# A change to a kernel

A Trainium2 kernel in raw Bass. Each change is traced through the code before it is run; then its result is given, and at the end why.

## The inputs

From the reference program:

~~~python
kernel_name = 'mk_macaron_d1_jaxref_r4_58db85'
~~~

The reference program's inputs, by name, type and shape:

~~~text
L0_attn_hidden_states: float32 [2, 1024, 512]
L0_attn_W_in: float32 [8512, 512]
L0_attn_conv_w: float32 [4352, 1, 4]
L0_attn_conv_b: float32 [4352]
L0_attn_dt_bias: float32 [64]
L0_attn_A_log: float32 [64]
L0_attn_D_param: float32 [64]
L0_attn_norm_w: float32 [4096]
L0_attn_W_out: float32 [512, 4096]
L0_ffn_router_w: float32 [8, 512]
L0_ffn_wg: float32 [8, 512, 256]
L0_ffn_wu: float32 [8, 512, 256]
L0_ffn_wd: float32 [8, 256, 512]
L0_ffn_sg_w: float32 [512, 256]
L0_ffn_sg_b: float32 [256]
L0_ffn_su_w: float32 [512, 256]
L0_ffn_su_b: float32 [256]
L0_ffn_sd_w: float32 [256, 512]
L0_ffn_sd_b: float32 [512]
~~~

## The kernel

This version passes the check below. Parts that the changes do not touch are left out, as marked.

~~~python
from contextlib import ExitStack
import concourse.bass as bass
from concourse import mybir
F32 = mybir.dt.float32
F32R = mybir.dt.float32r
BF16 = mybir.dt.bfloat16
I32 = mybir.dt.int32
ALU = mybir.AluOpType
ACT = mybir.ActivationFunctionType
AX = mybir.AxisListType
P = 128
D = 512
KT = D // P
BLK = 512
# ... lines 15 to 31 left out
def link(eng, sem, base=0):
# ... lines 33 to 39 left out
    def __init__(self, nc, ctx, sem, tiles, x_tile, xt_hi, xt_lo, ident, psum, xn=None):
        self.tiles, self.blocks = tiles, tiles // TPB
        self.x_tile, self.xt_hi, self.xt_lo, self.ident, self.psum = x_tile, xt_hi, xt_lo, ident, psum
        def sb(name, shape):
            return ctx.enter_context(nc.sbuf_tensor(f"{sem.phase}_{name}", shape, F32))
# ... lines 45 to 93 left out
    def high(self, eng, call, tiles):
        for t in tiles:
            eng.wait_ge(self.s_tr, call * self.tiles + t + 1)
            eng.activation(self.xt_hi[:, :, t * P:(t + 1) * P], self.psum(t), ACT.Copy).then_inc(self.s_hi, 1)
    def transposes(self, eng, call, tiles):
        T = self.tiles
# ... lines 100 to 118 left out
def ffn_phase(nc, phase, x, hidden, w, out, slots_in, slots_out, sem):
    E, _, I = w["wg"].shape
    IT = I // P
    T = x.shape[1]
    NB = T // TPB
# ... lines 124 to 132 left out
    XS, YS, GROUP, GROUPS = 3, 2, 4, 4
# ... lines 134 to 137 left out
        def sb(name, shape, dt=F32):
            return ctx.enter_context(nc.sbuf_tensor(f"{phase}_{name}", shape, dt))
        def ps(name, shape):
            return ctx.enter_context(nc.psum_tensor(f"{phase}_{name}", shape, F32))
# ... lines 142 to 147 left out
        xs = sb("xs", [P, XS, D])
# ... lines 149 to 167 left out
        best, first, weight = sb("best", [P, 2, T]), sb("first", [P, 2, T]), sb("weight", [P, 2, T])
# ... lines 169 to 172 left out
        slot_f, slot, ordered = sb("slot_f", [P, 2, T]), sb("slot", [P, 2, T], I32), sb("ordered", [P, 2, T], I32)
# ... lines 174 to 196 left out
        s_acc, s_y = sem("acc"), sem("y")
# ... lines 198 to 411 left out
            def round_out(t):
                act.wait_ge(s_raw_out, 16 * t + 16)
                act.activation(out_hi[:, t, :, :], raw_out[:, :, :], ACT.Copy).then_inc(s_round, 1)
# ... lines 415 to 556 left out
            def combine(n):
                dve.wait_ge(s_got[n % GROUPS], 16 * GROUP * (n // GROUPS + 1))
                for i in range(GROUP):
                    at = n * GROUP + i
                    k, t = at // T, at % T
                    if k == 1:
                        dve.wait_ge(s_comb, t + 1)
                    if t >= HALF or t < FIRST - HALF or (k == 1 and summed_first(t)):
                        dve.wait_ge(s_acc, acc_no(t))
                    dve.scalar_tensor_tensor(x[:, t, :], landing(at), share[:, k, t:t + 1], x[:, t, :],
                                             ALU.mult, ALU.add).then_inc(s_comb, 1)
# ... lines 568 to 849 left out
def mamba_phase(nc, phase, x, batches, w, spent):
    DI, _ = w["out_t"].shape
    HEADS = w["dt_bias"].shape[0]
    HD = DI // HEADS
    N = P
    T = x.shape[1] // batches
    NB = T // TPB
    CT = 2
    GC = CT * P
    GH = GC // HD
    G = DI // GC
    CPB = TPB
    UNITS = G * NB
    TAPS = w["conv_w"].shape[2]
    HALO = TAPS - 1
# ... lines 865 to 869 left out
    with ctx:
        sem = Sems(nc, ctx, phase)
        def sb(name, shape, dt=F32):
            return ctx.enter_context(nc.sbuf_tensor(f"{phase}_{name}", shape, dt))
        def ps(name, shape):
            return ctx.enter_context(nc.psum_tensor(f"{phase}_{name}", shape, F32))
# ... lines 876 to 881 left out
        skip = sb("skip", [P, DI // P])
# ... lines 883 to 889 left out
        bc = sb("bc", [P, 2, T * P])
# ... lines 891 to 893 left out
        cum = sb("cum", [P, T, HEADS])
        to_end = sb("to_end", [P, T, HEADS])
# ... lines 896 to 899 left out
        cum_g, exp_last_g, to_end_g = (sb(n, [P, T, GH]) for n in ("cum_g", "exp_last_g", "to_end_g"))
        cum_l = sb("cum_l", [P, 2, GH, 2 * P])
        state, decayed = sb("state", [P, GH, HD]), sb("decayed", [P, GH, HD])
        halo = sb("halo", [P, CT, HALO])
        xs = sb("xs", [P, 2, CT, BLK])
# ... lines 905 to 934 stand in the diff
        s_raw_x, s_raw_z, s_raw_out = sem("raw_x"), sem("raw_z"), sem("raw_out")
        s_split_x, s_split_z, s_split_out = sem("split_x"), sem("split_z"), sem("split_out")
        s_dtt, s_dtt_copy = sem("dtt"), sem("dtt_copy")
        s_dt, s_arg, s_u, s_soft, s_cum, s_cumc = (sem("dt"), sem("arg"), sem("u"), sem("soft"), sem("cum"),
                                                   sem("cumc"))
# ... lines 940 to 947 stand in the diff
                                                    sem("xdt"), sem("mix"))
        s_car, s_y, s_state, s_acc = sem("car"), sem("y"), sem("state"), sem("acc")
        s_xend, s_decayed, s_sqs, s_staged = sem("xend"), sem("decayed"), sem("sqs"), sem("staged")
        s_relu = sem("relu")
        s_round_x, s_round_z, s_round_out = sem("round_x"), sem("round_z"), sem("round_out")
# ... lines 953 to 955 left out
        cum_rows, exp_rows = (nc.dram_tensor(f"{phase}_{n}_rows", [batches, HEADS, T * P], F32).ap()
                              for n in ("cum", "exp"))
        s_var, s_vara, s_root, s_fin, s_add = (sem("var"), sem("vara"), sem("root"), sem("fin"),
                                               sem("add"))
        lns = LayerNorm(nc, ctx, sem, T, None, xt_hi, xt_lo, ident[:, :], None, xn=xs[:, 0, :, :])
# ... lines 961 to 976 left out
        def conv_base(k, gi):
            return gi * PAIR + (k * (G + 1) + 1) * PAIR
        def conv_end(k, gi, b, ct):
            return conv_base(k, gi) + ((ct + 1) * HALO if b == 0 else CT * HALO + (ct + 1) * 2 * HALO)
# ... lines 981 to 986 stand in the diff
            spent.clear(sp)
            in_t = w["in_t"].rearrange("(k p) c -> p k c", p=P)
            def load_in(stream, x0, z_steps, z0, n=GC):
# ... lines 990 to 992 left out
                sp.dma_start(raw_x[:, :, :], in_t[:, :, bass.ds(x0, GC)]).then_inc(s_raw_x, 16)
                sp.dma_start(raw_z[:, :, 0:n], in_t[:, :, bass.ds(z0, n)]).then_inc(s_raw_z, 16)
            def load_out(n, gi):
                if not isinstance(n, int) or n > 0:
# ... lines 997 to 1013 stand in the diff
                                 ).then_inc(s_rise[j], 16)
            for k in range(batches):
                sx, sz = k * (G + 1), k * (4 * G + 2)
                if k == 0:
                    load_in(sx, B0, sz, DT0, HEADS)
                    for rows, src in ((tap_rows, w["conv_w"].rearrange("(j p) a k -> j (p a k)", p=P)),
# ... lines 1020 to 1024 left out
                        sp.dma_start(rows, src).then_inc(s_small, 16)
# ... lines 1026 to 1028 left out
                sp.dma_start(cum_rows[k], cum_t).then_inc(s_stored, 16)
                sp.wait_ge(s_stored, k * 32 + 16)
                for j in range(2):
                    load_cum(k, 0, 0, j, first=True)
                sp.wait_ge(s_cumtc, k * 4 + 4)
                sp.dma_start(exp_rows[k], exp_t).then_inc(s_stored, 16)
# ... lines 1035 to 1055 stand in the diff
        def _(pool):
            build_identity(pool, ident[:, :], s_const, 0)
# ... lines 1058 to 1064 left out
            def low(hi, lo, raw, rounded, n, done):
                pool.wait_ge(rounded, n)
                pool.tensor_tensor(lo, raw, hi.bitcast(F32), ALU.subtract).then_inc(done, 2)
# ... lines 1068 to 1088 left out
            def add_squares(U, b, ct, first=False):
                pool.wait_ge(s_sq, U * CT + ct + 1)
                if not first:
                    pool.wait_ge(s_sqs, U * CT + ct)
                c = slice(b * BLK, (b + 1) * BLK)
                pool.tensor_tensor(square_sum[:, c], square_sum[:, c], zs[:, b, ct, :], ALU.add).then_inc(s_sqs, 1)
            def decay_x(k, gi, b, j, first=False):
# ... lines 1096 to 1120 stand in the diff
                def next_z(ct):
                    if b == 1 and not last_group:
                        low_z(k, gi, ct)
                def this_out(ct):
                    if b == 1:
                        low_out(k, gi, ct)
                def clear(c):
                    if first:
                        n = T // CPB
                        if k > 0:
                            pool.wait_ge(s_add, (k - 1) * T + (c + 1) * n)
# ... lines 1132 to 1169 stand in the diff
            for k in range(batches):
                if k == 0:
# ... lines 1172 to 1181 left out
                    pool.wait_ge(s_var, k)
                pool.memset(square_sum[:, :], 0.0).then_inc(s_clear, 1)
# ... lines 1184 to 1193 stand in the diff
                slot(k, G - 1, 0, last_group=True)
                slot(k, G - 1, 1, last=True, last_group=True)
            last_squares(batches - 1)
        @block.scalar
        def _(act):
            def first_tap(k, gi, b, ct, dst, tile, first=False):
                U, V = unit(k, gi, b)
                act.wait_ge(s_px, V * CT + ct + 1)
                if b == 0:
                    if not first:
                        act.wait_ge(s_conv, conv_end(k, gi - 1, 1, ct))
                    act.activation(halo[:, ct, :], p_proj[:, ct, BLK - HALO:BLK], ACT.Copy)
                act.activation(dst, p_proj[:, ct, :], ACT.Identity, bias=conv_bias[:, bass.ds(tile, 1)],
                               scale=taps[:, bass.ds(tile, 1), HALO]).then_inc(s_xraw, 1)
# ... lines 1208 to 1214 stand in the diff
            def silu_x(k, gi, parity, ct):
                act.wait_ge(s_conv, conv_end(k, gi, parity, ct))
                act.activation(xs[:, parity, ct, :], xs[:, parity, ct, :], ACT.Silu).then_inc(s_xs, 1)
            def silu_z(U, parity, ct, young=False):
                act.wait_ge(s_pz, U * CT + ct + 1)
# ... lines 1220 to 1225 left out
            def high(U, gi, b, ct, second=False):
                act.wait_ge(s_g, U * CT + ct + 1)
                if not second:
                    act.wait_ge(s_pout, U * TPB)
                act.activation(g_hi[:, ct, :], zs[:, b, ct, :], ACT.Copy,
                               scale=norm_w[:, bass.ds(gi * CT + ct, 1)]).then_inc(s_ghi, 1)
            def round_x(k, gi, V, ct):
                act.wait_ge(s_px, V * CT + CT + ct + 1)
                act.wait_ge(s_raw_x, gi * 16 + (k * (G + 1) + 3) * 16)
                act.activation(in_hi[:, ct, :, :], raw_x[:, :, ct * P:(ct + 1) * P], ACT.Copy).then_inc(s_round_x, 1)
# ... lines 1236 to 1240 left out
            def round_out(k, gi, U, ct, second):
                if ct == 0 and not second:
                    act.wait_ge(s_pout, U * TPB - TPB)
                act.wait_ge(s_raw_out, gi * 16 + (k * G * 16 + 16))
                act.activation(out_hi[:, ct, :], raw_out[:, ct, :], ACT.Copy).then_inc(s_round_out, 1)
# ... lines 1246 to 1248 left out
            def exponents(k, gi, b, c, young=False):
                U, _ = unit(k, gi, b)
                if c % 2 == 0:
                    act.wait_ge(s_cuml[c // 2], U * 16 + 16)
# ... lines 1253 to 1265 stand in the diff
            def first_round(k, bc=False, z=False, x=False):
                n = (k * (G + 1) + 1) * 16
                if bc:
                    if k > 0:
                        act.wait_ge(s_pz, k * UNITS * CT)
                        act.wait_ge(s_px, k * CONVS * CT)
                    act.wait_ge(s_raw_z, n)
                    act.activation(in_hi[:, CT, :, 0:HEADS], raw_z[:, :, 0:HEADS], ACT.Copy).then_inc(s_round_first, 1)
# ... lines 1274 to 1283 left out
                if x:
                    act.wait_ge(s_raw_x, n + 16)
                    for ct in range(CT):
                        act.wait_ge(s_px, (k * CONVS + NB - 1) * CT + ct + 1)
                        act.activation(in_hi[:, ct, :, :], raw_x[:, :, ct * P:(ct + 1) * P],
                                       ACT.Copy).then_inc(s_round_first, 1)
            def slot(k, gi, b, first=False, second=False, last=False, last_group=False):
                U, V = unit(k, gi, b)
                gn, bn = (gi, 1) if b == 0 else (gi + 1, 0)
                gp = gi if b == 1 else gi - 1
                more = last and k + 1 < batches
# ... lines 1295 to 1317 stand in the diff
                    lns.high(act, k + 1, range(T - 2))
                    dt_copy(k + 1, 0)
                    lns.high(act, k + 1, range(T - 2, T))
# ... lines 1321 to 1325 left out
                if not last:
                    for ct in range(CT):
                        silu_x(k, gn, bn, ct)
                    silu_z(U + 1, 1 - b, 0, first)
# ... lines 1330 to 1337 stand in the diff
            def vectors():
                act.wait_ge(s_turned, 1)
# ... lines 1340 to 1424 left out
        def _(dve):
            def conv_step(k, gi, b, ct, tile, dst, i):
                U, V = unit(k, gi, b)
# ... lines 1428 to 1431 left out
                if i == 1:
                    dve.wait_ge(s_xraw, V * CT + ct + 1)
                else:
                    dve.wait_ge(s_conv, n + per * (i - 2) + 1)
                dve.scalar_tensor_tensor(dst[:, i:BLK], p_proj[:, ct, 0:BLK - i], tap[:, 0, j:j + 1], dst[:, i:BLK],
                                         ALU.mult, ALU.add).then_inc(s_conv, 1)
                if b == 1:
                    if i > 1:
                        dve.wait_ge(s_conv, n + per * (i - 1))
                    dve.scalar_tensor_tensor(dst[:, 0:i], halo[:, ct, HALO - i:HALO], tap[:, 0, j:j + 1], dst[:, 0:i],
                                             ALU.mult, ALU.add).then_inc(s_conv, 1)
            def conv_x(k, gi, b, ct, steps):
                for i in steps:
# ... lines 1445 to 1452 stand in the diff
                for ct in range(CT):
                    dve.wait_ge(s_ghi, U * CT + ct + 1)
                    dve.scalar_tensor_tensor(g_lo[:, ct, :], zs[:, b, ct, :], norm_w[:, bass.ds(gi * CT + ct, 1)],
                                             g_hi[:, ct, :].bitcast(F32), ALU.mult, ALU.subtract).then_inc(s_glo, 1)
            def accumulate(U, b, t):
                dve.wait_ge(s_pout, U * TPB + t + 1)
# ... lines 1459 to 1482 stand in the diff
                                  p_tr[:, :].rearrange("p (c h d) -> p c h d", c=2, h=GH),
                                  dt[:, c:c + 2, heads].unsqueeze(3).broadcast_to([P, 2, GH, HD]),
                                  ALU.mult).then_inc(s_xdt, 1)
            def slot(k, gi, b, first=False, second=False, last=False, group0=False, nearly=False):
                U, V = unit(k, gi, b)
                more = last and k + 1 < batches
# ... lines 1489 to 1517 stand in the diff
                        conv_x(k, gn, bn, ct, steps)
                def add_out(t):
                    if not first:
                        accumulate(U - 1, bp, t)
                def next_stats(n):
                    if nearly and k + 1 < batches:
                        layer_norm_of(k + 1)
                        lns.stats(dve, k + 1, n)
                def next_rows(*tiles):
                    if more:
                        for t in tiles:
                            if t % TPB == 0:
                                lns.scale(dve, k + 1, t // TPB)
                            lns.rows(dve, k + 1, t)
                            if t >= 2:
# ... lines 1533 to 1572 stand in the diff
                for t in range(2 if last else 0, CPB):
                    add_out(t)
                    if more:
                        lns.low(dve, k + 1, T - CPB + t)
# ... lines 1577 to 1580 left out
            def mean_square(k):
                dve.wait_ge(s_var, k + 1)
                dve.tensor_scalar(var[:, :], p_var.rearrange("p (t a) -> p t a", a=2)[:, :, 0],
                                  1.0 / DI, RMS_EPS, ALU.mult, ALU.add).then_inc(s_vara, 1)
# ... lines 1585 to 1587 left out
            def finish(k, tiles):
                for t in tiles:
                    dve.scalar_tensor_tensor(x[:, k * T + t, :], total[:, t, :], rstd[:, t:t + 1],
                                             x[:, k * T + t, :], ALU.mult, ALU.add).then_inc(s_add, 1)
            layer_norm_of(0)
            lns.stats(dve, 0, 0)
            for k in range(batches):
# ... lines 1595 to 1666 left out
                def mask(j):
                    dve.wait_ge(s_score, k * 2 + j + 1)
                    dve.tensor_tensor(scores[:, 4 * j:4 * j + 4, :], p_out[:, j, :].rearrange("p (t l) -> p t l", t=4),
                                      causal[:, :].unsqueeze(1).broadcast_to([P, 4, P]),
                                      ALU.mult)
                conv_x(k, 0, 0, 0, range(1, TAPS))
# ... lines 1673 to 1679 stand in the diff
                    last_rstd(k - 1)
                    finish(k - 1, range(1))
# ... lines 1682 to 1701 left out
        def _(pe):
            def project(bank, piece, b):
                c = slice(b * BLK, (b + 1) * BLK)
                for kk in range(KT):
                    pe.matmul(bank, in_hi[:, piece, kk, :], xt_lo[:, kk, c], start=(kk == 0), stop=False)
                    pe.matmul(bank, in_hi[:, piece, kk, :], xt_hi[:, kk, c], start=False, stop=False)
                    last = pe.matmul(bank, in_lo[:, piece, kk, :], xt_hi[:, kk, c], start=False,
# ... lines 1709 to 1725 left out
            def project_out(k, gi, b, tiles, young=False):
                U, _ = unit(k, gi, b)
                for t in tiles:
# ... lines 1729 to 1735 left out
                    for ct in range(CT):
                        pe.matmul(p_out[:, t % 2, :], g_hi[:, ct, c], out_lo[:, ct, :], start=(ct == 0), stop=False)
                        pe.matmul(p_out[:, t % 2, :], g_hi[:, ct, c], out_hi[:, ct, :], start=False, stop=False)
                        last = pe.matmul(p_out[:, t % 2, :], g_lo[:, ct, c], out_hi[:, ct, :], start=False,
                                         stop=(ct == CT - 1))
                    last.then_inc(s_pout, 1)
            def rows(k, gi, b, j, first=False):
                U, V = unit(k, gi, b)
                if j == 0:
                    pe.wait_ge(s_xs, V * CT + CT - first)
                if not (first and j == 0):
                    pe.wait_ge(s_xdt, U * 2 + j)
                for c in range(2):
                    for ct in range(CT):
                        s = (2 * j + c) * P
                        mm = pe.transpose(p_tr[:, c * GC + ct * P:c * GC + (ct + 1) * P],
                                          xs[:, b, ct, s:s + P], ident[:, :])
                mm.then_inc(s_xtr, 1)
            def dt_columns(k, b):
                pe.wait_ge(lns.s_lo, k * T + (b + 1) * TPB)
# ... lines 1756 to 1762 stand in the diff
                        mm = pe.matmul(p_dt_t[b], ww[:, CT, kk, 0:HEADS], a[:, kk, c],
                                       start=(kk == 0 and j == 0), stop=(kk == KT - 1 and j == 2))
                mm.then_inc(s_dtt, 1)
            def slot(k, gi, b, first=False, second=False, last=False):
# ... lines 1767 to 1816 stand in the diff
                        dt_columns(k + 1, 0)
                    project_out(k, gp, bp, (2,))
# ... lines 1819 to 1827 left out
            def mean_square(k):
                pe.wait_ge(s_sqs, (k + 1) * UNITS * CT)
                pe.wait_ge(s_acc, (k + 1) * UNITS * TPB)
                for t in range(T):
                    mm = pe.matmul(p_var[:, 2 * t:2 * t + 2], square_sum[:, t * P:(t + 1) * P], ones[:, :],
# ... lines 1833 to 1924 left out
    batches, length, _ = hidden.shape
# ... lines 1926 to 1932 left out
        sem = KeptSems(nc, ctx)
# ... lines 1934 to 1939 left out
def kernel(**inputs):
# ... lines 1941 to 1945 left out
    def give(name, a):
        arrays[name] = np.ascontiguousarray(a)
        return nc.dram_tensor(name, arrays[name].shape, mybir.dt.from_np(arrays[name].dtype),
# ... lines 1949 to 1959 left out
~~~

## The check

Each version is built for the chip and then run in the instruction-level simulator with its race detector on. The run must end, and the outputs must be finite and agree with the reference within bounds. A version can fail by a data race, a semaphore race, a deadlock, NaN or inf, wrong values, a read of memory that it has not written, or a refusal by the build. The simulator fills memory that was never written with NaN and refuses most reads of bytes that still belong to an earlier tile.

## Change 1, to the kernel above

~~~diff
--- before.py
+++ after.py
@@ -905,30 +905,31 @@
         zs = sb("zs", [P, 2, CT, BLK])
         xdt = sb("xdt", [P, CPB, GH, HD])
         xend = sb("xend", [P, CPB, GH, HD])
-        mix = sb("mix", [P, 2, GH, P])
-        carry = sb("carry", [P, 2, CT, P])
+        mix = sb("mix", [P, CPB, GH, P])
+        carry = sb("carry", [P, CT, BLK])
         rise = sb("rise", [P, 2, CT, 2 * P])
         g_hi, g_lo = sb("g_hi", [P, CT, BLK], F32R), sb("g_lo", [P, CT, BLK], F32R)
-        soft_t, soft_m = sb("soft_t", [HEADS, T * P]), sb("soft_m", [P, T * HEADS])
+        soft_m = sb("soft_m", [P, T * HEADS])
         exp_t = xdt[0:HEADS, :, :, :].rearrange("p c h d -> p (c h d)")
-        cum_t = mix[0:HEADS, :, :, :].rearrange("p a h l -> p (a h l)")
+        cum_t = mix[0:HEADS, 0:2, :, :].rearrange("p a h l -> p (a h l)")
         work = [scores[:, 0:T // 2, :].rearrange("p t l -> p (t l)"), b_rows[:, 0:T // 2, :].rearrange("p t n -> p (t n)"),
                 soft_m[:, :]]
         spare = soft_m[:, 0:1]
-        dt_t = soft_t[:, :]
+        dt_t = mix[0:HEADS, 2:4, :, :].rearrange("p a h l -> p (a h l)")
         staged = total[0:CONV_TILES, 0:2, :].rearrange("p t d -> p (t d)")
         tap_rows, bias_rows = staged[:, 0:P * TAPS], staged[:, P * TAPS:P * TAPS + P]
         norm_rows = staged[0:DI // P, P * TAPS + P:P * TAPS + 2 * P]
         skip_all = total[:, 2, 0:HEADS]
         p_proj = ps("p_proj", [P, CT, BLK])
         p_tr, p_st = ps("p_tr", [P, BLK]), ps("p_st", [P, BLK])
-        p_y = ps("p_y", [P, 2, 2, CT, P])
+        p_diag = ps("p_diag", [P, CT, BLK])
+        p_off = p_st[:, GC:2 * GC].rearrange("p (h l) -> p h l", h=CT)
         p_out = ps("p_out", [P, 2, D])
         p_var = p_out[:, 0, 0:2 * T]
         p_taps = p_out[:, 0, 0:TAPS * CONV_TILES].rearrange("p (k j) -> p j k", k=TAPS)
         p_bias = p_out[:, 0, TAPS * CONV_TILES:(TAPS + 1) * CONV_TILES]
         p_norm = p_out[:, 0, (TAPS + 1) * CONV_TILES:(TAPS + 1) * CONV_TILES + DI // P]
-        p_y_flat, p_y_next = (p_y[:, i, :, :, :].rearrange("p a h d -> p (a h d)") for i in range(2))
+        p_y_flat, p_y_next = (p_diag[:, i, :] for i in range(2))
         p_dt_t = (p_tr[0:HEADS, :], p_y_next[0:HEADS, :])
         s_const, s_small, s_rate = sem("const"), sem("small"), sem("rate")
         s_turned, s_vec = sem("turned"), sem("vec")
@@ -940,8 +941,8 @@
         s_last, s_clamp, s_exps, s_cumt, s_cumtc = (sem("last"), sem("clamp"), sem("exps"), sem("cumt"),
                                                     sem("cumtc"))
         s_brow, s_browc, s_score, s_clear = sem("brow"), sem("browc"), sem("score"), sem("clear")
-        s_px, s_pz, s_xtr, s_y2, s_st, s_pout = (
-            sem("px"), sem("pz"), sem("xtr"), sem("y2"), sem("st"), sem("pout"))
+        s_px, s_pz, s_xtr, s_diag, s_off, s_st, s_pout = (
+            sem("px"), sem("pz"), sem("xtr"), sem("diag"), sem("off"), sem("st"), sem("pout"))
         s_xraw, s_xs, s_zs, s_exp, s_ghi, s_sq = (sem("xraw"), sem("xs"), sem("zs"), sem("exp"),
                                                   sem("ghi"), sem("sq"))
         s_conv, s_sum, s_g, s_glo, s_xdt, s_mix = (sem("conv"), sem("sum"), sem("g"), sem("glo"),
@@ -981,6 +982,12 @@
         def unit(k, gi, b):
             u = gi * NB + b
             return u + k * UNITS, u + NB + k * CONVS
+        def carried(k, gi, b, c):
+            return gi * (NB * CPB - 1) + (k * G * (NB * CPB - 1) + b * CPB + c)
+        def started(k, gi, b, c):
+            return gi * (NB * CPB - 1) + (k * G * (NB * CPB - 1) + b * CPB + min(c, CPB - 1 - b) + 1)
+        def faded(k, gi, b, c):
+            return gi * (NB * CPB - 2) + (k * G * (NB * CPB - 2) + b * CPB + min(c, CPB - 1 - b))
         block = ctx.enter_context(nc.Block())
         @block.sync
         def _(sp):
@@ -997,17 +1004,18 @@
                     sp.wait_ge(s_split_out, n * 4)
                 sp.dma_start(raw_out[:, :, :],
                              w["out_t"][bass.ds(gi * GC, GC), :].rearrange("(k p) d -> p k d", p=P)).then_inc(s_raw_out, 16)
-            def load_cum(k, gi, u, j, first=False):
+            def load_cum(k, gi, b, j, first=False):
+                U, _ = unit(k, gi, b)
                 if not first:
-                    sp.wait_ge(s_exp, gi * (NB * CPB) + ((k * UNITS + u - 1) * CPB + 2 * j + 2))
-                at = u % NB * BLK + j * 2 * P
-                rows = cum_rows[k, bass.ds(gi * GH + u // NB * GH, GH), at:at + 2 * P]
+                    sp.wait_ge(s_exp, U * CPB - CPB + 2 * j + 2)
+                at = b * BLK + j * 2 * P
+                rows = cum_rows[k, bass.ds(gi * GH, GH), at:at + 2 * P]
                 sp.dma_start(cum_l[:, j, :, :], rows.partition_broadcast(P)).then_inc(s_cuml[j], 16)
-            def load_rise(k, gi, u, j, first=False):
+            def load_rise(k, gi, b, j, first=False):
                 if not first:
-                    sp.wait_ge(s_car, gi * (NB * CPB) + ((k * UNITS + u - 1) * CPB + 2 * j + 2))
-                at = u % NB * BLK + j * 2 * P
-                rows = exp_rows[k, bass.ds(gi * GH + u // NB * GH, GH), at:at + 2 * P]
+                    sp.wait_ge(s_car, carried(k, gi, 0, 2 * j + 1) if b == 1 else carried(k, gi - 1, 1, 2 * j + 1))
+                at = b * BLK + j * 2 * P
+                rows = exp_rows[k, bass.ds(gi * GH, GH), at:at + 2 * P]
                 for a in range(P // HD):
                     sp.dma_start(rise[a * HD:(a + 1) * HD, j, :, :],
                                  rows.rearrange("(c a) l -> a c l", a=P // HD)[a].partition_broadcast(HD)
@@ -1035,21 +1043,20 @@
                 sp.wait_ge(s_stored, (k + 1) * 32)
                 for j in range(2):
                     load_rise(k, 0, 0, j, first=True)
-                load_cum(k, 0, 1, 0)
+                for j in range(2):
+                    load_cum(k, 0, 1, j)
                 with sp.Fori(1, G) as gi:
                     load_in(gi + (sx + 1), gi * GC + X0, gi * 4 + (sz + 2), gi * GC + Z0)
-                    load_cum(k, gi, -1, 1)
-                    load_rise(k, gi, -1, 0)
-                    load_cum(k, gi, 0, 0)
-                    load_rise(k, gi, -1, 1)
-                    load_cum(k, gi, 0, 1)
+                    for j in range(2):
+                        load_rise(k, gi - 1, 1, j)
+                        load_cum(k, gi, 0, j)
                     load_rise(k, gi, 0, 0)
+                    load_cum(k, gi, 1, 0)
                     load_out(gi + k * G, gi)
-                    load_cum(k, gi, 1, 0)
                     load_rise(k, gi, 0, 1)
+                    load_cum(k, gi, 1, 1)
                 if k + 1 < batches:
                     load_in(sx + G + 1, B0, sz + 4 * G + 2, DT0, HEADS)
-                load_cum(k, G - 1, 1, 1)
                 for j in range(2):
                     load_rise(k, G - 1, 1, j)
         @block.gpsimd
@@ -1096,25 +1103,24 @@
                 U, V = unit(k, gi, b)
                 pool.wait_ge(s_xdt, U * 2 + j + 1)
                 if not first:
-                    pool.wait_ge(s_st, U * CPB - CPB + 2 * j + 2)
+                    pool.wait_ge(s_st, started(k, gi, 0, 2 * j + 1) if b == 1 else started(k, gi - 1, 1, 2 * j + 1))
                 c = b * CPB + 2 * j
                 pool.tensor_tensor(xend[:, 2 * j:2 * j + 2, :, :], xdt[:, 2 * j:2 * j + 2, :, :],
                                    to_end_g[:, c:c + 2, :].unsqueeze(3).broadcast_to([P, 2, GH, HD]),
                                    ALU.mult).then_inc(s_xend, 1)
             def decay_scores(U, b, c):
                 pool.wait_ge(s_exp, U * CPB + c + 1)
-                pool.tensor_tensor(mix[:, c % 2, :, :], mix[:, c % 2, :, :],
+                pool.tensor_tensor(mix[:, c, :, :], mix[:, c, :, :],
                                    scores[:, b * CPB + c, :].unsqueeze(1).broadcast_to([P, GH, P]),
                                    ALU.mult).then_inc(s_mix, 1)
-            def slot(k, gi, b, first=False, second=False, last=False, group0=False, last_group=False):
+            def decay_state(k, gi, b, c):
+                pool.wait_ge(s_state, carried(k, gi, b, c))
+                pool.tensor_tensor(decayed[:, :, :], state[:, :, :],
+                                   exp_last_g[:, b * CPB + c, :].unsqueeze(2).broadcast_to([P, GH, HD]),
+                                   ALU.mult).then_inc(s_decayed, 1)
+            def slot(k, gi, b, first=False, second=False, last=False, last_group=False):
                 U, V = unit(k, gi, b)
                 gn, bn = (gi, 1) if b == 0 else (gi + 1, 0)
-                def decay_state(c):
-                    if b > 0 or c > 0:
-                        pool.wait_ge(s_state, U * CPB + c)
-                    pool.tensor_tensor(decayed[:, :, :], state[:, :, :],
-                                       exp_last_g[:, b * CPB + c, :].unsqueeze(2).broadcast_to([P, GH, HD]),
-                                       ALU.mult).then_inc(s_decayed, 1)
                 def next_x(ct):
                     if b == 0 and not last_group:
                         low_x(k, gi, ct)
@@ -1132,38 +1138,44 @@
                         else:
                             pool.wait_ge(s_vec, VECTORS)
                         pool.memset(total[:, c * n:(c + 1) * n, :], 0.0).then_inc(s_clear, 1)
-                decay_state(0)
-                decay_scores(U, b, 1)
+                def next_scores(c):
+                    if not last:
+                        decay_scores(U + 1, bn, c)
+                if first:
+                    decay_scores(U, b, 2)
+                decay_x(k, gi, b, 1, first)
+                decay_state(k, gi, b, 1)
+                if first:
+                    decay_scores(U, b, 3)
                 clear(0)
                 next_z(0)
-                decay_x(k, gi, b, 1, first)
-                decay_state(1)
                 next_z(1)
-                decay_scores(U, b, 2)
+                this_out(0)
+                this_out(1)
                 clear(1)
-                this_out(0)
-                if last:
-                    this_out(1)
-                decay_state(2)
-                next_x(0)
-                decay_scores(U, b, 3)
+                decay_state(k, gi, b, 2)
+                next_scores(0)
+                if not first:
+                    add_squares(U - 1, 1 - b, 0, second)
+                next_scores(1)
+                if b == 0:
+                    decay_state(k, gi, b, 3)
                 clear(2)
                 if not first:
-                    add_squares(U - 1, 1 - b, 0, second)
+                    add_squares(U - 1, 1 - b, 1)
                 if last and k + 1 < batches:
                     first_dt(k + 1)
                     for ct in range(CT):
                         first_x(k + 1, 0, ct)
-                decay_state(3)
+                next_x(0)
+                next_scores(2)
                 clear(3)
-                if not first:
-                    add_squares(U - 1, 1 - b, 1)
-                if not last:
-                    this_out(1)
                 next_x(1)
+                if b == 0:
+                    decay_state(k, gi, 1, 0)
                 if not last:
                     decay_x(k, gn, bn, 0)
-                    decay_scores(U + 1, bn, 0)
+                next_scores(3)
             def last_squares(k):
                 for ct in range(CT):
                     add_squares((k + 1) * UNITS - 1, NB - 1, ct)
@@ -1184,10 +1196,11 @@
                 if k > 0:
                     pool.wait_ge(s_pout, k * UNITS * TPB)
                 decay_x(k, 0, 0, 0, first=True)
-                decay_scores(k * UNITS, 0, 0)
+                for c in range(2):
+                    decay_scores(k * UNITS, 0, c)
                 slot(k, 0, 0, first=True)
                 pool.wait_ge(s_clear, (k + 1) * CLEARS)
-                slot(k, 0, 1, second=True, group0=True)
+                slot(k, 0, 1, second=True)
                 with pool.Fori(1, G - 1) as gi:
                     slot(k, gi, 0)
                     slot(k, gi, 1)
@@ -1208,7 +1221,7 @@
             def tap_x(k, gi, b, ct, young=False):
                 U, V = unit(k, gi, b)
                 if not young:
-                    act.wait_ge(s_g, U * CT - CT)
+                    act.wait_ge(s_g, U * CT - 2 * CT + ct + 1)
                 first_tap(k, gi, b, ct, xs[:, b, ct, :], gi * CT + ct)
             def tap_bc(k, b, ct):
                 first_tap(k, -1, b, ct, bc[:, ct, b * BLK:(b + 1) * BLK], DI // P + ct, first=k == 0)
@@ -1253,13 +1266,13 @@
                 if b == 0 and c == 0:
                     act.wait_ge(s_staged, gi + (k * G + 1))
                 if not young:
-                    act.wait_ge(s_y2, U * CPB + c - 1)
+                    act.wait_ge(s_diag, U * 2 - 2 + c // 2 + 1)
                 for h in range(GH):
-                    ins = act.activation(mix[:, c % 2, h, :], cum_l[:, c // 2, h, c % 2 * P:(c % 2 + 1) * P], ACT.Relu,
+                    ins = act.activation(mix[:, c, h, :], cum_l[:, c // 2, h, c % 2 * P:(c % 2 + 1) * P], ACT.Relu,
                                          bias=cum_g[:, b * CPB + c, h:h + 1], scale=-1.0)
                 ins.then_inc(s_relu, 1)
                 act.wait_ge(s_relu, U * CPB + c + 1)
-                act.activation(mix[:, c % 2, :, :], mix[:, c % 2, :, :], ACT.Exp, scale=-1.0).then_inc(s_exp, 1)
+                act.activation(mix[:, c, :, :], mix[:, c, :, :], ACT.Exp, scale=-1.0).then_inc(s_exp, 1)
             def dt_copy(k, b):
                 act.wait_ge(s_dtt, k * NB + b + 1)
                 act.activation(dt_t[:, b * BLK:(b + 1) * BLK], p_dt_t[b], ACT.Copy).then_inc(s_dtt_copy, 1)
@@ -1295,23 +1308,30 @@
                 if more:
                     for i in range(NB):
                         lns.root(act, k + 1, i)
+                if first:
+                    for c in (2, 3):
+                        exponents(k, gi, b, c, young=True)
+                if b == 1:
+                    for ct in range(CT):
+                        round_out(k, gi, U, ct, k == 0 and second)
                 if not first:
-                    for ct in range(CT):
-                        high(U - 1, gp, 1 - b, ct, second)
+                    high(U - 1, gp, 1 - b, 0, second)
                 if not last:
                     tap_x(k, gn, bn, 0, first)
-                exponents(k, gi, b, 2)
+                if not first:
+                    high(U - 1, gp, 1 - b, 1, second)
+                if not last:
+                    exponents(k, gn, bn, 0)
+                if b == 0 and not last_group:
+                    round_x(k, gi, V, 0)
+                if not last:
+                    exponents(k, gn, bn, 1)
+                    tap_x(k, gn, bn, 1, first)
                 if not first:
                     for ct in range(CT):
                         square(U - 1, 1 - b, ct)
-                if b == 1:
-                    for ct in range(CT):
-                        round_out(k, gi, U, ct, k == 0 and second)
-                elif not last_group:
-                    round_x(k, gi, V, 0)
                 if not last:
-                    tap_x(k, gn, bn, 1, first)
-                exponents(k, gi, b, 3)
+                    exponents(k, gn, bn, 2)
                 if more:
                     first_round(k + 1, bc=True)
                     layer_norm_of(k + 1)
@@ -1330,8 +1350,7 @@
                     if b == 0 and not last_group:
                         round_x(k, gi, V, 1)
                     silu_z(U + 1, 1 - b, 1, first)
-                    exponents(k, gn, bn, 0)
-                    exponents(k, gn, bn, 1)
+                    exponents(k, gn, bn, 3)
                 if b == 0 and not last_group:
                     for ct in range(CT):
                         round_z(k, gi, U, ct)
@@ -1445,8 +1464,8 @@
                     conv_step(k, gi, b, ct, gi * CT + ct, xs[:, b, ct, :], i)
             def gate(k, gi, b):
                 U, V = unit(k, gi, b)
-                dve.wait_ge(s_sum, U * CPB + CPB)
                 for ct in range(CT):
+                    dve.wait_ge(s_sum, U * CT + ct + 1)
                     dve.wait_ge(s_zs, U * CT + ct + 1)
                     dve.tensor_tensor(zs[:, b, ct, :], xs[:, b, ct, :], zs[:, b, ct, :], ALU.mult).then_inc(s_g, 1)
             def gate_low(U, gi, b):
@@ -1459,24 +1478,25 @@
                 tile = b * TPB + t
                 dve.tensor_tensor(total[:, tile, :], p_out[:, t % 2, :], total[:, tile, :],
                                   ALU.add).then_inc(s_acc, 1)
-            def stage(k, gi, first=False):
+            def stage_cum(k, gi, first=False):
+                U, _ = unit(k, gi, 0)
+                if not first:
+                    dve.wait_ge(s_exp, U * CPB)
+                dve.tensor_copy(cum_g[:, :, :], cum[:, :, bass.ds(gi * GH, GH)]).then_inc(s_staged, 1)
+            def stage_ends(k, gi, first=False):
                 heads = bass.ds(gi * GH, GH)
                 U, _ = unit(k, gi, 0)
                 if not first:
-                    dve.wait_ge(s_exp, U * CPB)
-                    dve.wait_ge(s_decayed, U * CPB)
+                    dve.wait_ge(s_decayed, faded(k, gi, 0, 0))
                     dve.wait_ge(s_xend, U * 2)
-                    dve.wait_ge(s_state, U * CPB)
-                dve.memset(state[:, :, :], 0.0)
-                dve.tensor_copy(cum_g[:, :, :], cum[:, :, heads])
                 dve.tensor_copy(exp_last_g[:, :, :], exp_last[:, :, heads])
-                dve.tensor_copy(to_end_g[:, :, :], to_end[:, :, heads]).then_inc(s_staged, 1)
+                dve.tensor_copy(to_end_g[:, :, :], to_end[:, :, heads])
             def times_dt(k, gi, b, j, first=False):
                 U, V = unit(k, gi, b)
                 heads = bass.ds(gi * GH, GH)
                 dve.wait_ge(s_xtr, U * 2 + j + 1)
                 if not first:
-                    dve.wait_ge(s_y2, U * CPB - CPB + 2 * j + 2)
+                    dve.wait_ge(s_diag, U * 2 - 2 + j + 1)
                     dve.wait_ge(s_xend, U * 2 - 2 + j + 1)
                 c = b * CPB + 2 * j
                 dve.tensor_tensor(xdt[:, 2 * j:2 * j + 2, :, :],
@@ -1489,29 +1509,33 @@
                 heads = bass.ds(gi * GH, GH)
                 gn, bn = (gi, 1) if b == 0 else (gi + 1, 0)
                 gp, bp = (gi, 0) if b == 1 else (gi - 1, 1)
-                def combine(c):
-                    n = U * CPB + c
-                    cols = slice(c * P, (c + 1) * P)
-                    dve.wait_ge(s_y2, n + 1)
-                    if c % 2 == 0:
+                def carry_of(c):
+                    if (b, c) == (0, 0):
+                        return
+                    dve.wait_ge(s_off, carried(k, gi, b, c))
+                    if c % 2 == 0 or (b, c) == (0, 1):
                         dve.wait_ge(s_rise[c // 2], U * 32 + 32)
-                    dve.tensor_tensor(carry[:, c % 2, :, :], p_y[:, c % 2, 1, :, :],
+                    dve.tensor_tensor(carry[:, :, c * P:(c + 1) * P], p_off,
                                       rise[:, c // 2, :, c % 2 * P:(c % 2 + 1) * P], ALU.mult).then_inc(s_car, 1)
-                    dve.wait_ge(s_st, n + 1)
-                    dve.wait_ge(s_decayed, n + 1)
-                    dve.tensor_tensor(state[:, :, :], p_st[:, 0:GC].rearrange("p (h d) -> p h d", h=GH),
-                                      decayed[:, :, :], ALU.add).then_inc(s_state, 1)
-                    for ct in range(CT):
-                        done = dve.scalar_tensor_tensor(xs[:, b, ct, cols], xs[:, b, ct, cols],
-                                                        skip[:, bass.ds(gi * CT + ct, 1)], p_y[:, c % 2, 0, ct, :],
-                                                        ALU.mult, ALU.add)
-                    done.then_inc(s_y, 1)
-                def add_carry(c):
-                    n = U * CPB + c
-                    cols = slice(c * P, (c + 1) * P)
-                    dve.wait_ge(s_car, n + 1)
-                    dve.wait_ge(s_y, n + 1)
-                    dve.tensor_tensor(xs[:, b, :, cols], xs[:, b, :, cols], carry[:, c % 2, :, :],
+                def next_state(c):
+                    if (b, c) == (NB - 1, CPB - 1):
+                        return
+                    ends = p_st[:, 0:GC].rearrange("p (h d) -> p h d", h=GH)
+                    dve.wait_ge(s_st, started(k, gi, b, c))
+                    if (b, c) == (0, 0):
+                        dve.tensor_copy(state[:, :, :], ends).then_inc(s_state, 1)
+                    else:
+                        dve.wait_ge(s_decayed, faded(k, gi, b, c))
+                        dve.tensor_tensor(state[:, :, :], ends, decayed[:, :, :], ALU.add).then_inc(s_state, 1)
+                def add_skip(ct):
+                    dve.wait_ge(s_diag, U * 2 + 2)
+                    dve.scalar_tensor_tensor(xs[:, b, ct, :], xs[:, b, ct, :], skip[:, bass.ds(gi * CT + ct, 1)],
+                                             p_diag[:, ct, :], ALU.mult, ALU.add).then_inc(s_y, 1)
+                def add_carry(ct):
+                    lo = (1 - b) * P
+                    dve.wait_ge(s_car, carried(k, gi, b, CPB - 1))
+                    dve.wait_ge(s_y, U * CT + ct + 1)
+                    dve.tensor_tensor(xs[:, b, ct, lo:BLK], xs[:, b, ct, lo:BLK], carry[:, ct, lo:BLK],
                                       ALU.add).then_inc(s_sum, 1)
                 def conv(ct, steps):
                     if not last:
@@ -1533,40 +1557,43 @@
                                 lns.low(dve, k + 1, t - 2)
                 if more:
                     layer_norm_of(k + 1)
+                carry_of(0)
+                next_state(0)
                 if not first:
                     gate(k, gp, bp)
-                combine(0)
+                elif k > 0:
+                    finish(k - 1, range(6, T))
+                if b == 1 and not last:
+                    stage_cum(k, gn)
+                next_rows(0, 1)
+                next_stats(0)
+                conv(0, (1, 2, 3))
+                carry_of(1)
+                next_state(1)
                 if not first:
                     gate_low(U - 1, gp, 1 - b)
-                elif k > 0:
-                    finish(k - 1, range(6, T))
-                next_rows(0, 1)
-                conv(0, (1,))
-                next_stats(0)
-                add_carry(0)
-                combine(1)
-                conv(0, (2,))
-                conv(0, (3,))
-                add_carry(1)
                 next_rows(2, 3)
-                conv(1, (1,))
-                next_stats(1)
                 if last:
                     add_out(0)
-                combine(2)
+                add_skip(0)
+                carry_of(2)
+                next_state(2)
                 if last and not more:
                     add_out(1)
-                conv(1, (2, 3))
-                add_carry(2)
+                conv(1, (1, 2, 3))
+                next_stats(1)
                 next_rows(4, 5)
                 if more:
                     add_out(1)
-                combine(3)
+                add_skip(1)
+                carry_of(3)
+                next_state(3)
+                for ct in range(CT):
+                    add_carry(ct)
                 if not last:
                     if b == 1:
-                        stage(k, gn)
+                        stage_ends(k, gn)
                     times_dt(k, gn, bn, 0)
-                add_carry(3)
                 if more:
                     gate(k, gi, b)
                 next_rows(6, 7)
@@ -1673,7 +1700,8 @@
                 mask(0)
                 conv_x(k, 0, 0, 1, range(1, TAPS))
                 dve.wait_ge(s_exps, k * 2 + 2)
-                stage(k, 0, first=True)
+                stage_cum(k, 0, first=True)
+                stage_ends(k, 0, first=True)
                 dve.wait_ge(s_stored, (k + 1) * 32)
                 times_dt(k, 0, 0, 0, first=True)
                 if k > 0:
@@ -1756,7 +1784,7 @@
                 if b == 0:
                     pe.wait_ge(s_split_z, k * (4 * G + 2) + 2)
                 elif k > 0:
-                    pe.wait_ge(s_y, k * UNITS * CPB)
+                    pe.wait_ge(s_y, k * UNITS * CT)
                 c = slice(b * BLK, (b + 1) * BLK)
                 for kk in range(KT):
                     for j, (a, ww) in enumerate([(xt_lo, in_hi), (xt_hi, in_lo), (xt_hi, in_hi)]):
@@ -1767,50 +1795,67 @@
                 U, V = unit(k, gi, b)
                 gn, bn = (gi, 1) if b == 0 else (gi + 1, 0)
                 gp, bp = (gi, 0) if b == 1 else (gi - 1, 1)
-                def recur(c):
+                def off(c):
+                    if (b, c) == (0, 0):
+                        return
                     s = (b * CPB + c) * P
-                    if not (first and c < 2):
-                        pe.wait_ge(s_y, U * CPB + c - 1)
-                    if not (first and c == 0):
-                        pe.wait_ge(s_state, U * CPB + c)
-                    pe.wait_ge(s_mix, U * CPB + c + 1)
-                    if c % 2 == 0:
-                        pe.wait_ge(s_xdt, U * 2 + c // 2 + 1)
+                    pe.wait_ge(s_state, carried(k, gi, b, c))
+                    if k > 0 or not (first and c == 1):
+                        pe.wait_ge(s_car, carried(k, gi, b, c) - 1)
                     for ct in range(CT):
-                        pe.matmul(p_y[:, c % 2, 1, ct, :], state[:, 2 * ct:2 * ct + 2, :].rearrange("p h d -> p (h d)"),
-                                  bc[:, 1, s:s + P], start=True, stop=True)
-                    for h in range(GH):
-                        rows_of = slice(h % 2 * HD, (h % 2 + 1) * HD)
-                        mm = pe.matmul(p_y[rows_of, c % 2, 0, h // 2, :], xdt[:, c, h, :], mix[:, c % 2, h, :],
-                                       start=True, stop=True)
-                    mm.then_inc(s_y2, 1)
+                        mm = pe.matmul(p_off[:, ct, :], state[:, 2 * ct:2 * ct + 2, :].rearrange("p h d -> p (h d)"),
+                                       bc[:, 1, s:s + P], start=True, stop=True)
+                    mm.then_inc(s_off, 1)
+                def start(c):
+                    if (b, c) == (NB - 1, CPB - 1):
+                        return
                     if c % 2 == 0:
                         pe.wait_ge(s_xend, U * 2 + c // 2 + 1)
                     pe.matmul(p_st[:, 0:GC], b_rows[:, b * CPB + c, :],
                               xend[:, c, :, :].rearrange("p h d -> p (h d)"), start=True,
                               stop=True).then_inc(s_st, 1)
+                def diag(j):
+                    pe.wait_ge(s_mix, U * CPB + 2 * j + 2)
+                    pe.wait_ge(s_xdt, U * 2 + j + 1)
+                    if j == 0 and not first:
+                        pe.wait_ge(s_y, U * CT)
+                    for c in (2 * j, 2 * j + 1):
+                        for h in range(GH):
+                            rows_of = slice(h % 2 * HD, (h % 2 + 1) * HD)
+                            mm = pe.matmul(p_diag[rows_of, h // 2, c * P:(c + 1) * P], xdt[:, c, h, :], mix[:, c, h, :],
+                                           start=True, stop=True)
+                    mm.then_inc(s_diag, 1)
                 def next_columns(*tiles):
                     if last and k + 1 < batches:
                         if tiles[0] == 0:
                             pe.wait_ge(s_zs, U * CT + CT)
                             layer_norm_of(k + 1)
                         lns.transposes(pe, k + 1, tiles)
-                recur(0)
+                off(0)
+                start(0)
                 if not last:
                     project_x(k, gn, bn, 0)
-                recur(1)
+                diag(0)
+                if not first:
+                    diag(1)
+                off(1)
+                start(1)
                 if not last:
                     project_x(k, gn, bn, 1)
-                if last:
+                else:
                     next_columns(0, 1)
                     project_out(k, gp, bp, (0,))
-                recur(2)
+                off(2)
+                start(2)
                 if last:
                     next_columns(2, 3)
                     project_out(k, gp, bp, (1,))
                 else:
                     project_z(k, gn, bn, 0)
-                recur(3)
+                if first:
+                    diag(1)
+                off(3)
+                start(3)
                 if last:
                     next_columns(4, 5)
                     if k + 1 < batches:
~~~

### Trace

1. The diff, hunk by hunk.
 - Buffers: `mix` becomes four chunk slots and `carry` becomes [P, CT, BLK]. `soft_t` goes, with `dt_t` placed over `mix[2:4]`. `p_y` becomes `p_diag` (2 banks), and `p_off` is the upper half of `p_st`.
 - Semaphores: `s_y2` splits into `s_diag` and `s_off`.
 - Helpers: `carried`, `started` and `faded`.
 - SP: `load_cum`/`load_rise` waits and loop order.
 - Pool: `decay_x`, `decay_scores`, `decay_state` and slot order.
 - ACT: `tap_x` wait, exponents one unit ahead, and `round_out` earlier.
 - DVE: `gate` per ct, `stage` split in two, `combine` split into `carry_of`, `next_state` and `add_skip`, and `add_carry` per ct.
 - PE: `recur` split into `off`, `start` and `diag`; `dt_columns` wait.

2. Counts. The forms use CPB = 4 and NB = 2. States are made for chunks 0..6 of a group, 7 increments. `carried(0,0,0,1)`=1, `(0,0,1,0)`=4, `(0,0,1,3)`=7, and the next group's `(0,1)` is 8. `off` and `carry_of` skip (0,0), giving 7 increments each, so chunk c ends at c. `started`: chunk 0 gives 1, (1,2) gives 7, and (1,3) is clamped to 7. Decays run for 1, 2, 3, (1,0), (1,1), (1,2), six in all: `faded(1,0)`=4, `(1,2)`=6. Pool issues 1, 2, 3, (1,0) in the b=0 slot and 1, 2 in the b=1 slot. The counts agree.

3. Is `state` overwritten under a reader? `next_state(c)` waits for `s_st` of `start(c)`. PE issues `start(c)` after `off(c)`, and the Trainium skill's TensorE page says matmuls complete in program order. Pool's read is covered by the `s_decayed` wait. For (0,0), `start(0)` follows the previous group's `off(3)`, and DVE already waited for the sixth decay. Closed. `decayed` is rewritten only after `s_state` of the preceding chunk, which follows its reader.

4. `mix` and `xdt`. Exponent c of unit U waits for `s_diag >= 2U-2+c//2+1`, the previous unit's `diag(c//2)`. `times_dt` waits for the same diag and for `s_xend`. `decay_x` of b=1, j=1 waits for `started(k,gi,0,3)`=4; b=0, j=1 waits for the previous group's 7. All readers are covered.

5. Does `dt_t` over `mix[2:4]` collide in the last slot of a batch? `dt_copy(k+1, 0)` waits for `s_dtt` from `dt_columns(k+1, 0)`. PE issues that after the last unit's `diag(0)` and `diag(1)`, which waited for `s_mix`. Closed. On entry, the young exponents 2 and 3 follow c=0, which waits for `s_staged` from DVE's `stage_cum` after `s_exps`. The exact readers of `dt_t` are in left-out lines.

6. `stage_cum` waits for `s_exp >= U*CPB` with U the next group's first unit. ACT made those exponents in the b=0 slot, and the next group's first exponent waits for `s_staged`. `stage_ends` waits for 6 decays per group and 2 xends per unit; its data reaches Pool through the later `s_xdt` and `s_state`. No stale read found.

7. Deadlock in the first slot? DVE's `add_skip(0)` waits for `s_diag >= 2`, and PE issues `diag(1)` only after `off(2)`, `start(2)` and `project_z(0)`. `off(2)` needs state 2, which `next_state(1)` gives before `add_skip(0)`. `start(2)` needs xend 2, which Pool issues early. `conv(0, (1, 2, 3))` has been issued too. `diag(1)` needs mix 4: ACT does exponents 2 and 3 near slot start, and Pool scales 3 after decay 1, which needs only state 1. No cycle. The later slots of a batch run both diags before `off(1)`.

8. SP order, gi=1: `load_rise(0,1,0)` waits `s_car` 1, `load_cum(1,0,0)` waits `s_exp` 6, rise j=1 waits 3, and cum j=1 waits 8; all four are met by slot (0,0). Then `load_rise(1,0,0)` waits 5, `load_cum(1,1,0)` waits `s_exp` 10 (slot (0,1)), rise j=1 waits 7, and cum j=1 waits 12. Each comes from an earlier slot than its consumer. A middle gi only adds 7 and 8; for the last group, the rise of b=1 follows the loop. `load_in`'s own wait is left out.

9. `add_skip` waits for both diags, and the next `diag(0)` waits for `s_y >= U*CT`. `add_carry` starts at column 128 for b=0, where `carry` was not written, and at 0 for b=1. `tap_x` waits for the gate of the same xs parity and ct: U=2, ct=0 needs 1. `round_out` waits for `s_pout` U*TPB-TPB, the last use of the old weights. Fine.

10. PSUM placement. `p_st` is [P, 512] fp32, one whole bank. `p_off = p_st[:, GC:2 * GC]`, with the two ct pieces filling columns 256..511, lies in the bank that `start` writes at `p_st[:, 0:GC]`. Each matmul is a complete group with `start=True`, which clears bits and not data, so values survive.

11. Are DVE's read and PE's write of that bank ordered? PE, unit 0, c=1: `off(1)` ends with `mm.then_inc(s_off, 1)`. Then `start(1)` is issued; c is odd, so it has no wait at all. DVE's `carry_of(1)` passes `dve.wait_ge(s_off, carried(...))` = 1 and reads `p_off`. Nothing makes `start(1)` wait for `s_car`, and `carry_of(1)` does not wait for `s_st`; only `next_state(1)` after it does. The next `off(2)` waits for `s_state` 2 and `s_car` 1, too late for this pair. For c=2 `start` waits only for `s_xend`, which says nothing of DVE. A PE write and a DVE read thus touch one bank, on all the same partitions, unordered.

12. Do disjoint columns excuse it? The Trainium skill's PSUM page says two engines on one bank × quadrant at once collide even at disjoint columns, that hardware does not arbitrate, and that guarding must be by bank. The old `recur` kept `p_y[:, c % 2]` away from PE until `s_y`, with `p_st` alone in its bank. The new (0,0) `start` beside the previous group's `carry_of(3)` is a second such pair. Byte ranges do not overlap, so a detector working by bytes alone would stay silent.

13. SBUF: `mix` +4096, `carry` +2048 and `soft_t` -4096 bytes if GH is 4 and T is 8, a small growth; the total cannot be formed.

14. Weighing: counts, hazards by byte and progress all close. What remains is the unordered sharing of `p_st`'s bank by `start(c)` and `carry_of(c)`, present from the first unit's chunk 1 on. The forecast is a PSUM bank conflict, with the reservation that a bytewise detector would let the version pass.

Verdict before the run: it fails with a data race (chance of passing: 45 in 100).

### Result

The version failed with a data race.

~~~text
PsumBankConflict: PSUM bank conflict (core 0): DVE READ(mamba_p_st) and the earlier PE WRITE(mamba_p_st) both use PSUM bank 3, partitions 0-31, and nothing orders them: the earlier instruction is PE instruction #1660 and engine DVE is only synchronized with PE instructions through #1659.
Prior Instruction I-12868 :  PE Matmult out=[dt.float32@mamba_p_st_set:[[512, 128], [1, 256]]] in=[dt.float32@mamba_xend_set+256:[[1024, 128], [1, 256]], dt.float32@mamba_b_rows_set+128:[[1024, 128], [1, 128]]] start_tensor_calc=True stop_tensor_calc=True tile_size=(128, 128) tile_position=(0, 0)  update:S[mamba_st]++1
Current Instruction I-10962 : DVE TensorTensor wait:S[mamba_rise0]>=32 out=[dt.float32@mamba_carry_set+128:[[1024, 128], [512, 2], [1, 128]]] in=[dt.float32@mamba_p_st_set+256:[[512, 128], [1, 256]], dt.float32@mamba_rise_set+128:[[1024, 128], [256, 2], [1, 128]]] op=AluOpType.mult  update:S[mamba_car]++1
~~~

## Trying a fix

Step 11 found it: PE #1660, updating `mamba_st`, is `start(1)`, DVE is synchronized only through #1659, `off(1)`, and the multiply into `mamba_carry` is `carry_of(1)`. The read must follow `start(c)` too; `next_state(c)` already needs that wait, so DVE gains no new dependency.

~~~diff
--- before.py
+++ after.py
@@ -1514,4 +1514,5 @@
                         return
                     dve.wait_ge(s_off, carried(k, gi, b, c))
+                    dve.wait_ge(s_st, started(k, gi, b, c))
                     if c % 2 == 0 or (b, c) == (0, 1):
                         dve.wait_ge(s_rise[c // 2], U * 32 + 32)
~~~

`carry_of(c)` now follows `start(c)`, and the next `off` waits for `s_state` and `s_car`. At (1,3) the count stays 7; the next group's `start(0)` is ordered through `add_carry`, `times_dt`, `s_xdt` and `s_xend`. `next_state` waited for the same count immediately afterwards, so no cycle arises. The remaining risk is a later fault, perhaps around left-out uses at the batch boundary; passing is likely. Chance of passing: 77 in 100.

The patched version passed the check.

The run confirms that ordering `carry_of(c)` after `start(c)` lets the version pass; the patched version was not run on a chip. The patch cures the fault. It removes the overlap of the `carry_of` multiply with `start(c)`, which is the fault itself. At (1,3) `next_state` returns before any wait, so the sentence on its wait does not hold there; its wait at (1,2) had already passed the same count, 7. That #1659 is `off(1)` is inferred, as the message prints the instruction only for #1660, and the batch-boundary risk was a guess at left-out lines.

## Why change 1 failed

The deciding rule is on the Trainium skill's PSUM page: accesses of two engines to one bank × quadrant must be ordered, disjoint columns included. Before the change, DVE read `p_st` after `s_st`, and within a batch the next matmul of `recur` into that bank followed its wait for `s_state`.

On a chip an overlap raises `PSUM_COLLISION` and can corrupt the read (not run).

The trace in hindsight. The forecast was right. Steps 11 and 12 decided it, with the very pair of the message.

Step 12 is false in one part: `start` at (0,0) beside the previous group's `carry_of(3)` "is a second such pair". It is ordered: `add_carry` waits for `s_car` at `carried(k, gi, b, CPB - 1)`, 7 for the first group, before `times_dt`. That raises `s_xdt` for `decay_x`, whose `s_xend` is what `start` awaits. The patched version passed with no wait added to `start`.

Step 11 is too wide where it says that `s_xend` "says nothing of DVE": `s_xend` follows DVE's `times_dt` through `s_xdt`. The `times_dt` that `start(2)` depends on comes before `carry_of(2)`, since `diag(1)` needs it and `add_skip(0)` waits for that diag, so in the slots after a batch's first the pair at c=2 is still unordered.

The result settles the doubt in step 14: the check on PSUM works by bank and partitions, not by bytes alone. Steps 5 and 8 left parts to unprinted lines, and step 13 assumed GH and T.

To carry over. When a change moves a buffer into the free columns of a PSUM bank that another matmul writes, check that every access by another engine to any part of the bank is ordered with every PE write to that bank in the same 32-partition quadrant. The same holds for any two engines that share a bank. A semaphore raised before the second matmul does not by itself order that matmul with the reader.
